# A change to a kernel

A Trainium2 kernel in raw Bass. Each change is traced through the code before it is run; then its result is given, and at the end why.

## The inputs

From the reference program:

~~~python
kernel_name = 'mk_seq_postln_d1_jaxref_r8_557d6e'
~~~

The reference program's inputs, by name, type and shape:

~~~text
L0_attn_x: float32 [8, 512, 128]
L0_attn_Wq: float32 [128, 128]
L0_attn_Wk: float32 [128, 64]
L0_attn_Wv: float32 [128, 64]
L0_attn_Wo: float32 [128, 128]
L0_attn_lambda_q1: float32 [4]
L0_attn_lambda_k1: float32 [4]
L0_attn_lambda_q2: float32 [4]
L0_attn_lambda_k2: float32 [4]
L0_attn_rms_w: float32 [8]
L0_ffn_router_w: float32 [128, 8]
L0_ffn_router_b: float32 [8]
L0_ffn_w1: float32 [8, 128, 1024]
L0_ffn_w2: float32 [8, 512, 128]
~~~

## The kernel

This version passes the check below. Parts that the changes do not touch are left out, as marked.

~~~python
import math
from contextlib import ExitStack
import numpy as np
import concourse.bass as bass
from concourse import mybir
F32 = mybir.dt.float32
BF16 = mybir.dt.bfloat16
U32 = mybir.dt.uint32
I32 = mybir.dt.int32
ALU = mybir.AluOpType
ACT = mybir.ActivationFunctionType
AX = mybir.AxisListType
B, T, E = 8, 512, 128
P = 128
H, KVH = 16, 8
HD = E // H // 2
NI = T // P
# ... lines 18 to 24 left out
MINUS_ONES = float(np.uint32(0xBF80BF80).view(np.float32))
Q_PART = [0, 0, 0, 1, 1, 2]
K_PART = [0, 1, 2, 0, 1, 0]
TERMS = len(Q_PART)
L = 64
NB = T // L
# ... lines 31 to 33 left out
SUPER = KVH // 2
# ... lines 35 to 40 left out
STEPS = [(0, 1), (2, 3), (3, 2), (4, 5), (5, 4), (6, 7), (7, 6), (8, 8)]
PIECES = [(0, 0, 256), (0, 256, T), (2, 448, T), (1, 64, 288), (1, 288, T), (4, 384, T), (3, 128, T), (5, 192, T),
          (6, 320, T), (7, 256, T)]
# ... lines 44 to 48 left out
NSLOT = B * T // SLOT + NX - 1
NTILE = B * T // P
PAD = T + SLOT
REGION = B * T + PAD
GROUP_BATCH = [B - 3, B - 2, B - 1]
FULL = [-((NX * (SLOT - 1) - T * (b + 1)) // SLOT) for b in GROUP_BATCH[:2]]
COUNT = [FULL[0], FULL[1] - FULL[0], NSLOT - FULL[1]]
FIRST = [0, FULL[0], FULL[1]]
BLOCKS = B * T // P + NX - 1 - 2 * FULL[1]
# ... lines 58 to 61 left out
WIDE = [2] * FIRST[2] + [2 if i < PAIRS else 1 for i in ORDER]
# ... lines 63 to 84 left out
TAIL_NO = {use: n for n, use in enumerate(TAIL)}
JOBS = {"weigh": (6, 10, 3), "guess": (7, 4, 5), "stats": (9, 17, 6), "choose": (11, 9, 8), "chance": (12, 0, 2),
        "place": (12, 8, 3)}
JOBS_SHORT = {"stats": (8, 9), "choose": (9, 7), "chance": (9, 12), "place": (9, 13)}
def jobs_at(g, u):
    for b in range(B - 1):
        for name, (lag, first, steps) in JOBS.items():
            if b == B - 2 and name in JOBS_SHORT:
                lag, first = JOBS_SHORT[name]
                if (SUPER * b + lag, first) == (g, u):
                    for k in range(steps):
                        yield name, b, k
            else:
                k = (g - SUPER * b - lag) * NU + u - first
# ... lines 99 to 142 left out
                    st_out += 4 if name == "v" else 1
                    st_at.append(st_out)
    return nat, st, nat_at, st_at
NAT_NO, ST_NO, NAT_OUT, ST_OUT = rings()
NAT_RING, ST_RING = 3, 4
def build(nc, xT, x, wq, wv, wo, lam, rms, router_w, router_b, w12, c_rope, c_sign, c_ident, c_mask, c_tri, c_iota,
          c_rows, c_pad, out):
    with ExitStack() as ctx:
        def sb(name, shape, dt=F32):
            return ctx.enter_context(nc.sbuf_tensor(name, shape, dt))
        def bank(name, width=512):
            return ctx.enter_context(nc.psum_tensor(name, [P, width], F32))
        def sem(name):
            return ctx.enter_context(nc.semaphore(name))
        qk_parts = nc.dram_tensor("qk_parts", (B, 2, 2, SUPER * 2, TERMS, HD // 2, 4, T), BF16).ap()
# ... lines 158 to 163 stand in the diff
        unit_h = bits[:, 1, :].rearrange("p (h m) -> p h m", h=2)
        mask_h, turned_h = (bits[:, 2 + 2 * i:4 + 2 * i, :].rearrange("p h (n t) -> p h n t", n=2) for i in range(2))
# ... lines 166 to 172 stand in the diff
        lam_s = sb("lam_s", [P, 4, HD])
        lam_p = sb("lam_p", [P, 2, HD])
        lam_d = sb("lam_d", [P, 4])
        lam_n = sb("lam_n", [P, 1])
        rms_s = sb("rms_s", [P, 1])
        rms_c = sb("rms_c", [P, 1])
        rw_s = sb("rw_s", [P, NX])
        rb_s = sb("rb_s", [P, NX])
        half = sb("half", [P, NI])
        xt_s = sb("xt_s", [P, T])
        xr = sb("xr", [P, 4, T])
        rot = sb("rot", [P, 2, T])
        rest = sb("rest", [P, 2, T])
        parts = sb("parts", [P, 2, 3, T], BF16)
        v_aug = sb("v_aug", [P, 2, KVH, NB, 32])
        qd = sb("qd", [P, 2, 2, 2, T], BF16)
        kd = sb("kd", [P, 2, 2, 2, T], BF16)
# ... lines 190 to 194 left out
        work = sb("work", [P, NU * T])
        prob = work[:, :].rearrange("p (i r t) -> p i r t", i=NC, r=2)
        ot = sb("ot", [P, T])
# ... lines 198 to 208 left out
        dt_s = sb("dt_s", [P, T])
# ... lines 210 to 215 left out
        x1t = sb("x1t", [P, T])
# ... lines 217 to 271 left out
        xr_flat = xr[:, :, :].rearrange("p i t -> p (i t)")
        xs = xr_flat[:, 0:XS].rearrange("p (n a d) -> p n a d", n=RING, a=SLOT // P)
        xst = xr_flat[:, XS:XS + 2 * SLOT].rearrange("p (n t) -> p n t", n=2)
        sa = sb("sa", [P, NF, SLOT])
        u_s = sb("u_s", [P, 2, NF, SLOT])
        ymix, ynorm = (sb(name, [P, 2, SLOT // P, E]) for name in ("ymix", "ynorm"))
        bst2 = sb("bst2", [P, SLOT // P, 6])
        bag2 = sb("bag2", [P, 2, SLOT // P, 2])
        var2 = sb("var2", [P, 2, SLOT // P])
        rstd2 = sb("rstd2", [P, 2, SLOT // P])
        shift2 = sb("shift2", [P, 2, SLOT // P])
        banks = [bank(f"bank{i}") for i in range(8)]
        nat_b, st_b, pv_b = banks[0:3], banks[3:7], banks[7]
        s_wq = sem("s_wq")
        s_wv = sem("s_wv")
# ... lines 287 to 292 stand in the diff
        s_xn = sem("s_xn")
        s_half = sem("s_half")
        s_mzero = sem("s_mzero")
        s_vzero = sem("s_vzero")
        s_lam = sem("s_lam")
        s_lexp = sem("s_lexp")
        s_won = sem("s_won")
        s_first = sem("s_first")
        s_xr = sem("s_xr")
        s_split = [sem("s_split_q"), sem("s_split_k")]
        s_written = [sem("s_written_q"), sem("s_written_k")]
        s_vaug = sem("s_vaug")
        s_qd = [sem(f"s_qd{i}") for i in range(SUPER)]
        s_kd = [sem(f"s_kd{i}") for i in range(SUPER)]
        s_nat = sem("s_nat")
# ... lines 308 to 352 left out
        def wait(eng, s, n):
            if not isinstance(n, int) or n > 0:
                eng.wait_ge(s, n)
        def nat_wait(eng, no):
            if no >= NAT_RING:
                eng.wait_ge(s_nfree, NAT_OUT[no - NAT_RING])
        def st_wait(eng, no):
            if no >= ST_RING:
                eng.wait_ge(s_sfree, ST_OUT[no - ST_RING])
# ... lines 362 to 367 left out
        def emptied(eng, name, n):
            if (name, n) in TAIL_NO:
                eng.wait_ge(s_tfree, TAIL_NO[name, n] + 1)
            elif name in FOR_DVE:
                eng.wait_ge(s_nfree, NAT_OUT[NAT_NO[name, n]])
            else:
                eng.wait_ge(s_sfree, ST_OUT[ST_NO[name, n]])
# ... lines 375 to 377 left out
        def over(a, shape, axis):
            return a.unsqueeze(axis).to_broadcast(shape)
        io_floor, io_ceil, io_j, io_row = (iota[:, 16 * i:16 * i + 16] for i in range(4))
        io_code, io_region = (iota[:, 64 + NX * i:64 + NX * i + NX] for i in range(2))
        io_upto = iota[:, 80:80 + NX * NX].rearrange("p (e f) -> p e f", e=NX)
        io_two, io_index = (iota[:, 144 + 32 * i:176 + 32 * i].rearrange("p (a k) -> p a k", a=2) for i in range(2))
        io_off = iota[:, 208:224]
        io_lane, io_p = iota[:, 224:224 + SLOT // P], iota[:, 226:227]
        io_token = iota[:, 227:227 + NTILE]
        consts = [(ident[:, :], c_ident), (wo_s[:, :], wo),
                  (lam_s[:, :, :].rearrange("p a d -> p (a d)"), lam.partition_broadcast(P)), (rms_s[:, :], rms),
                  (rw_s[:, :], router_w), (rb_s[:, :], router_b.partition_broadcast(P)),
                  (tri[:, :, :], c_tri), (iota[:, :], c_iota),
                  (row_u[:, :, :].rearrange("p j a -> p (j a)"), c_rows)]
# ... lines 392 to 403 stand in the diff
            for r in range(2):
                lo = group_of(s, r)
                eng.dma_start(dst[lo:lo + KROWS, s % 2].rearrange("p v j t -> p (v j t)"),
# ... lines 407 to 412 stand in the diff
        def _(sp):
            def max_out(s):
                wait(sp, s_sfree, ST_OUT[ST_NO["turn_max", s]])
                for j in range(2):
                    sp.dma_start(max_rows[s, :, :, :, j].rearrange("r k v q l -> (r k v) q l"),
                                 mturn[:, L * j:L * j + L]).then_inc(s_mw, 16)
            def max_in(s):
                wait(sp, s_mw, 32 * (s + 1))
                for r in range(2):
                    lo = group_of(s, r) + KROWS
                    sp.dma_start(qd[lo:lo + MAXROWS, s % 2].rearrange("p v j t -> p (v j t)"),
                                 max_rows[s, r].rearrange("k v j q l -> k (v j q l)")).then_inc(s_mrow[s % SUPER], 16)
            sp.dma_start(xt_s[:, :], xT[:, 0]).then_inc(s_xt, 16)
            def operands(s):
                b, q = s // SUPER, s % SUPER
# ... lines 428 to 442 stand in the diff
                if g + 1 < NS:
                    operands(g + 1)
                if 0 <= g - 1 < NS:
                    max_out(g - 1)
                    max_in(g - 1)
                for a in range(2):
                    if batch_of(g, a - 3):
                        write_parts(sp, batch_of(g, a - 3), a)
                b = batch_of(g, -2)
                if b and b + 1 < B:
                    wait(sp, s_sfree, ST_OUT[ST_NO["v", b]])
                    sp.dma_start(xt_s[:, :], xT[:, b + 1]).then_inc(s_xt, 16)
                for b in range(B - 1):
                    if g == SUPER * b + (CHAIN_SHORT if b == B - 2 else CHAIN)["wo"][0] + 1:
                        emptied(sp, "wo", b)
                        sp.dma_start(xn[:, :, :], x[(b + 1) * T:(b + 2) * T, :].rearrange("(i p) d -> p i d", p=P))\
                            .then_inc(s_xn, 16)
            def weights(j):
                if j in FIRST:
                    sp.wait_ge(s_es, FIRST.index(j) + 1)
                wait(sp, s_y, j - RING + 1)
                c = COLUMN[j]
                row = sp.value_load(es_i[0:1, c:c + 1], min_val=0, max_val=(NX - 1) * P)
                sp.dma_start(wbuf[:, j % RING, :], w12[bass.ds(row, P), :]).then_inc(s_wg[j % RING], 16)
            for j in range(RING):
                weights(j)
            wait(sp, s_st, ST_NO["k2", B - 1] + 1)
            for j in range(NSLOT):
                if j == RING:
                    sp.wait_ge(s_pad, 1)
                    sp.wait_ge(s_spare, 16)
                    for e in range(NX):
                        row = sp.value_load(pad_i[0:1, e:e + 1], min_val=0, max_val=SORTED_ROWS - PAD)
                        sp.dma_start(x_sorted[bass.ds(row, PAD), :], c_pad).then_inc(s_padded, 16)
                if j >= RING:
                    weights(j)
                if j in FIRST:
                    i = FIRST.index(j)
                    if i == 2:
                        wait(sp, s_padded, 16 * NX)
                    wait(sp, s_base, i + 1)
                    wait(sp, s_scat[i], 16 * NI * (1 if i else GROUP_BATCH[0] + 1))
                if j >= RING:
                    wait(sp, s_ln, ln_before(j - RING) + 1 + WIDE[j - RING])
                c = COLUMN[j]
                row = sp.value_load(base_i[0:1, c:c + 1], min_val=0, max_val=SORTED_ROWS - SLOT)
                sp.dma_start(xs[:, j % RING, 0:WIDE[j], :], x_sorted[bass.ds(row, P * WIDE[j]), :]
                             .rearrange("(a p) d -> p a d", p=P)).then_inc(s_xs[j % RING], 16)
            for par in range(2):
                sp.wait_ge(s_outs[par], outs_before(NSLOT, par))
        @block.tensor
        def _(pe):
# ... lines 495 to 498 left out
            def mask(bk, lo, h, wide, table, first, step, cols, start):
                for c in range(2):
                    pe.matmul(bk[L * c:L * c + L, :].rearrange("p (n t) -> p n t", t=L)[:, first:first + step * (wide - 1) + 1:step, cols],
                              unit_h[lo:lo + L // 2, h, :], table[lo:lo + L // 2, h, 0:wide, cols],
                              start=start, stop=True, skip_group_check=not start)
            def nat_mask(s, u):
                i = CH[u // 2]
                bk, lo = nat_bank(s, u), group_of(s, u % 2)
                first, step, wide = (NB - 1 - i, i, 2) if 0 < i < NB else (NB - 1, 1, 1)
                mask(bk, lo, 0, wide, mask_h, first, step, slice(0, L), True)
                mask(bk, lo, 1, wide, mask_h, first, step, slice(L // 2, L), False)
            def nat_part(s, u, second):
                i = CH[u // 2]
                bk, lo, wa = nat_bank(s, u), group_of(s, u % 2), L * (NB - i)
                n, cols, keys = (i - 1, slice(wa, T), T - wa) if second else (NB - 1 - i, slice(0, wa), wa)
                for c in range(2):
                    m = pe.matmul(bk[L * c:L * c + L, cols], qd[lo:lo + KROWS, s % 2, second, c, L * n:L * n + L],
# ... lines 516 to 518 left out
            def st_mask(s, u):
                i = CH[u // 2]
                bk, lo = st_bank(s, u), group_of(s, 1 - u % 2)
                step, wide = (NB - i, 2) if 0 < i < NB else (NB, 1)
                mask(bk, lo, 1, wide, turned_h, 0, step, slice(0, L), True)
                mask(bk, lo, 0, wide, turned_h, 0, step, slice(0, L // 2), False)
            def st_part(s, u, second):
                i = CH[u // 2]
                bk, lo, wa = st_bank(s, u), group_of(s, 1 - u % 2), L * (NB - i)
                n, cols, queries = (NB - i, slice(wa, T), slice(wa, T)) if second else (i, slice(0, wa), slice(L * i, T))
                for c in range(2):
                    m = pe.matmul(bk[L * c:L * c + L, cols],
                                  kd[lo:lo + KROWS + MAXROWS, s % 2, second, c, L * n:L * n + L],
                                  qd[lo:lo + KROWS + MAXROWS, s % 2, second, c, queries],
                                  start=False, stop=True, skip_group_check=True)
                return m
            def scores(g, u):
                i = CH[u // 2]
                has_nat, has_st = g < NS, 0 <= g - LAG < NS
                if has_nat:
                    if u == 0:
                        wait(pe, s_kd[g % SUPER], LOADED * (g // SUPER + 1))
                        wait(pe, s_qd[g % SUPER], LOADED * (g // SUPER + 1))
# ... lines 542 to 559 left out
            def pv(s, piece):
                kv, vb = 2 * (s % SUPER), (s // SUPER) % 2
                step, lo, hi = PIECES[piece]
                of = STEPS[step]
                wait(pe, s_sfree, ST_OUT[ST_NO["exp", s, 2 * max(of) + 1]])
                if piece == 0:
                    wait(pe, s_ot, s)
                    if s % SUPER == 0 and s:
                        wait(pe, s_sfree, ST_OUT[ST_NO["v", s // SUPER]])
                for v in range(2):
                    pos = of[v]
                    kb = CH[pos] if v == 0 else NB - CH[pos]
                    for r in range(2):
                        t = 2 * v + r
                        back = L * kb if v == 0 else 0
                        m = pe.matmul(pv_b[32 * t:32 * t + 32, lo:hi], v_aug[:, vb, kv + v, kb, :],
# ... lines 576 to 585 stand in the diff
                                  stop=True)
                return m
            def project_v(bk):
                for i in range(NI):
                    m = pe.matmul(bk[:, L * i:L * i + L], xt_s[:, i * P:(i + 1) * P], wv_s[:, :], start=True, stop=True)
                return m
            def use(name, n):
                bk, done, no, _ = place(name, n)
                if (name, n) in TAIL_NO:
                    wait(pe, s_tfree, no)
                elif name in FOR_DVE:
                    nat_wait(pe, no)
                else:
                    st_wait(pe, no)
                if name == "turn_max":
                    wait(pe, s_msp, 4 * (n + 1))
                    m = pe.transpose(bk[0:96, 0:P // 2].bitcast(BF16),
                                     msplit[:, :, :, :].rearrange("p c k q -> p (c k q)"), ident_b[:, :])
                elif name == "turn_ot":
                    wait(pe, s_const, ALL_CONST)
                    wait(pe, s_ot, n + 1)
                    for i in range(NI):
                        m = pe.transpose(bk[:, i * P:(i + 1) * P], ot[:, i * P:(i + 1) * P], ident[:, :])
                elif name == "turn_attn":
                    wait(pe, s_post, 4 * n + 4)
                    for i in range(NI):
                        m = pe.transpose(bk[:, i * P:(i + 1) * P],
                                         dn[:, 16 * i:16 * i + 16, :].rearrange("p n v -> p (n v)"), ident[:, :])
                elif name == "wo":
                    pe.wait_ge(s_won, 1)
                    emptied(pe, "turn_attn", n)
                    for i in range(NI):
                        m = pe.matmul(bk[:, i * P:(i + 1) * P], dt_s[:, i * P:(i + 1) * P], wo_n[:, :],
                                      start=True, stop=True)
                elif name == "turn_x1":
                    wait(pe, s_x1, 4 * n + 4)
                    for i in range(NI):
                        m = pe.transpose(bk[:, i * P:(i + 1) * P], x1_all[:, NI * n + i, 0:E], ident[:, :])
                elif name == "router":
                    emptied(pe, "turn_x1", n)
                    for i in range(NI):
                        m = pe.matmul(bk[:, i * P:(i + 1) * P].rearrange("p (c e) -> p c e", e=NX),
                                      x1t[:, i * P:(i + 1) * P], over(rw_s[:, :], [P, P // NX, NX], 1),
                                      start=True, stop=True)
                elif name == "rank":
                    wait(pe, s_rt, RT_STEPS * n + 8)
                    own = bk[:, 0:NI * NX].rearrange("p (i e) -> p i e", i=NI)
                    pe.matmul(own, tri[:, 0, :], chosen[:, n % 2, :, :], start=True, stop=True)
                    for i in range(NI - 1):
                        shape = [P, NI - 1 - i, NX]
                        m = pe.matmul(own[:, i + 1:NI, :], tri[:, 1, :], over(chosen[:, n % 2, i, :], shape, 1),
                                      start=False, stop=True, skip_group_check=True)
                    if n:
                        m = pe.matmul(own, tri[:, 1, :], over(cnt[:, n, :], [P, NI, NX], 1), start=False, stop=True,
                                      skip_group_check=True)
                    if n in GROUP_BATCH:
                        m = pe.matmul(bk[:, NI * NX:NI * NX + NX], tri[:, 1, :], cnt[:, n + 1, :], start=True, stop=True)
                elif name == "v":
                    m = project_v(bk)
                else:
# ... lines 646 to 660 stand in the diff
                for t in range(NC):
                    for u in (2 * t, 2 * t + 1):
                        scores(g, u)
                    for name, n in uses(g, t):
                        use(name, n)
                    if 0 <= g - LAG < NS:
                        for piece in PV_AT.get(t, []):
                            pv(g - LAG, piece)
                    if 0 <= g - LAG - 1 < NS:
                        for piece in PV_TAIL_AT.get(t, []):
                            pv(g - LAG - 1, piece)
            def turn_x(j):
                k, n = j // RING, j % RING
                if j == 0:
                    wait(pe, s_sfree, ST_OUT[-1])
                wait(pe, s_xs[n], 16 * (k + 1))
                wait(pe, s_xst, j)
                for a in range(WIDE[j]):
                    m = pe.transpose(banks[4][:, a * P:(a + 1) * P], xs[:, n, a, 0:E], ident[:, :])
                m.then_inc(s_xturn, 1)
            def hidden(j, between=None):
# ... lines 682 to 686 left out
                for f in range(NF):
                    wait(pe, s_u, NF * (j - 1) + f + 1)
                    for h in range(2):
                        m = pe.matmul(banks[f][:, h * SLOT:h * SLOT + P * WIDE[j]],
# ... lines 691 to 695 left out
            def down(j):
# ... lines 697 to 700 left out
                for a in range(WIDE[j]):
                    for f in range(NF):
                        m = pe.matmul(banks[5 + n % 2][:, a * P:(a + 1) * P],
# ... lines 704 to 724 left out
            down(2)
            hidden(4)
            turn_x(5)
            down(3)
            hidden(5)
            turn_x(6)
            down(4)
            hidden(6)
            turn_x(7)
            down(5)
            for j in range(FIRST[2], NSLOT):
                hidden(j)
                if j + 1 < NSLOT:
                    turn_x(j + 1)
                down(j - 1)
# ... lines 740 to 748 stand in the diff
                no = ST_NO["exp", s, u]
                wait(act, s_st, no + 1)
                if s:
                    piece = max(n for n in range(NPV) if pos in STEPS[PIECES[n][0]])
                    wait(act, s_pv, NPV * (s - 1) + piece + 1)
                nc.scalar.activation(prob[:, pos, r, :], st_b[no % ST_RING][:, :], ACT.Exp,
                                     scale=HD ** -0.5).then_inc(s_sfree, 1)
            def take_v(src, bn, done):
                for j in range(2):
                    for h in range(2):
                        nc.scalar.activation(v_aug[L * j:L * j + L, bn % 2, :, h:NB:2, VW * j:VW * j + 2 * HD],
                                             src[L * h:L * h + L, 0:NI * L]
                                             .rearrange("p (i k v) -> p k i v", k=KVH, v=2 * HD),
                                             ACT.Copy).then_inc(done, 1)
            def take(name, n):
                if name in FOR_DVE:
                    return
                bk, done, no, free = place(name, n)
                wait(act, done, no + 1)
                if name == "v":
                    wait(act, s_pv, NPV * SUPER * (n - 1))
                    take_v(bk, n, s_sfree)
                    return
                if name == "turn_max":
                    wait(act, s_mw, 32 * n)
                    dst, src = mturn[:, :], bk[0:96, 0:P // 2].bitcast(BF16)
                elif name == "turn_ot":
# ... lines 776 to 778 left out
                    dst = on_s[:, :, 2 * q:2 * q + 2, :, :].rearrange("p i k r c -> p i (k r) c")
                    src = bk[:, :].rearrange("p (i t c) -> p i t c", i=NI, t=4)[:, :, :, 0:2 * VW]
                elif name == "turn_attn":
                    if n:
                        emptied(act, "wo", n - 1)
                    dst, src = dt_s[:, :], bk[:, :]
                elif name[0] in "qk":
                    a, cols = "qk".index(name[0]), HALF[len(name) - 1]
                    wait(act, s_split[a], 4 * n)
                    dst, src = rot[:, a, cols], bk[:, cols]
                else:
                    if n:
                        emptied(act, "router", n - 1)
                    dst, src = x1t[:, :], bk[:, :]
                nc.scalar.activation(dst, src, ACT.Copy).then_inc(free, 1)
            def chances(b):
                wait(act, s_rt, RT_STEPS * b + 2)
                wait(act, s_rt, RT_STEPS * (b - 1) + 9)
                nc.scalar.activation(chance[:, :, :].rearrange("p i e -> p (i e)"),
                                     less[:, :, :].rearrange("p i e -> p (i e)"), ACT.Exp).then_inc(s_rexp, 1)
            def take_ot(s):
                wait(act, s_pv, NPV * (s + 1))
                nc.scalar.activation(ot[:, :], pv_b[:, :], ACT.Copy).then_inc(s_ot, 1)
            def part(a, k):
                if k == 0:
                    wait(act, s_first, a + 1)
# ... lines 805 to 822 stand in the diff
            nc.scalar.dma_start(xn[:, :, :], x[0:T, :].rearrange("(i p) d -> p i d", p=P)).then_inc(s_xn, 16)
            act.wait_ge(s_lam, 2)
            nc.scalar.activation(lam_d[:, 2:4], lam_d[:, 0:2], ACT.Exp).then_inc(s_lexp, 1)
            for g in range(PHASES):
                for t in range(NC):
                    if t == 2 and 0 <= g - LAG - 1 < NS:
                        take_ot(g - LAG - 1)
                    if 0 <= g - LAG < NS:
                        exp(g - LAG, 2 * t)
                        exp(g - LAG, 2 * t + 1)
                    for name, n in uses(g, t):
                        take(name, n)
                    b = chain_at("chances", g, t)
                    if b is not None:
                        chances(b)
# ... lines 838 to 845 left out
            def silu(j):
                for f in range(NF):
# ... lines 848 to 851 left out
                    nc.scalar.activation(sa[:, f, 0:P * WIDE[j]], banks[f][:, 0:P * WIDE[j]], ACT.Silu).then_inc(s_silu, 1)
# ... lines 853 to 870 left out
        def _(pool):
            pool.memset(half[:, :], -0.5).then_inc(s_half, 1)
            pool.memset(kd[:, :, :, :, :].rearrange("p n v j t -> p (n v j t)").bitcast(F32), MINUS_ONES)\
                .then_inc(s_kminus, 1)
            pool.memset(v_aug[:, :, :, :, :].rearrange("p b k n v -> p (b k n v)"), 0.0).then_inc(s_vzero, 1)
            for j in range(2):
                pool.wait_ge(s_vzero, j + 1)
                pool.memset(v_aug[L * j:L * j + L, :, :, :, VW * j + 2 * HD:VW * j + VW]
                            .rearrange("p b k n v -> p (b k n) v"), 1.0).then_inc(s_vzero, 1)
            def turn(bn, i):
                wait(pool, s_xt, 16 * (bn + 1))
                if i == 0 and bn > 1:
                    wait(pool, s_st, ST_NO["k2", bn - 1] + 1)
                nc.gpsimd.tensor_tensor(xr[:, i, :], xt_s[:, :], rope[:, i, :], ALU.mult).then_inc(s_xr, 1)
            def split(bn, a, k):
                wait(pool, s_split[a], 4 * bn + k)
# ... lines 887 to 893 stand in the diff
                    m = nc.gpsimd.tensor_tensor(rest[:, a, :], rot[:, a, :], parts[:, a, 0, :], ALU.subtract)
                elif k == 2:
                    m = nc.gpsimd.tensor_copy(parts[:, a, 1, :], rest[:, a, :])
                else:
                    m = nc.gpsimd.tensor_tensor(parts[:, a, 2, :], rest[:, a, :], parts[:, a, 1, :], ALU.subtract)
                m.then_inc(s_split[a], 1)
            def split_max(s):
                src = mt[:, s % 2, :, :, :].rearrange("p r v q -> p r (v q)")
                n = 4 * s
                wait(pool, s_mt, 2 * (s + 1))
                if s:
                    wait(pool, s_sfree, ST_OUT[ST_NO["turn_max", s - 1]])
                nc.gpsimd.tensor_copy(msplit[:, :, 0, :], src).then_inc(s_msp, 1)
                wait(pool, s_msp, n + 1)
                nc.gpsimd.tensor_tensor(mrest[:, :, :], src, msplit[:, :, 0, :], ALU.subtract).then_inc(s_msp, 1)
# ... lines 909 to 956 left out
                wait(pool, s_rstd, 2 * b + 2)
                for i in range(NI):
                    nc.gpsimd.tensor_scalar(x1_all[:, NI * b + i, 0:E], res[:, i, :], bag[:, i, 0:1], rstd[:, i:i + 1],
                                            ALU.subtract, ALU.mult).then_inc(s_x1, 1)
            def sort(b):
                wait(pool, s_x1, NI * (b + 1))
                pool.wait_ge(s_zero, 3)
                wait(pool, s_rt, RT_STEPS * b + 10)
                wait(pool, s_pos, b + 1)
                if b == B - 1:
                    wait(pool, s_padded, 16 * NX)
                for n in range(NI * b, NI * b + NI):
                    nc.gpsimd.indirect_dma_start(out=x_sorted,
                                                 out_offset=bass.IndirectOffsetOnAxis(pos_u[:, n:n + 1], 0),
# ... lines 971 to 976 stand in the diff
                        split_max(g - 1)
                    for a in range(2):
                        b = batch_of(g, a - 3)
                        if b and t < 4:
                            split(b, a, t)
                    b = batch_of(g, -4)
                    if b and t < 4:
                        turn(b, t)
                    b = batch_of(g, 6)
                    if b is not None:
                        if t == 6:
                            over_total(b)
                        if t == 7:
                            difference(b)
# ... lines 991 to 1029 left out
                spread(j)
                scatter(j - 1)
            scatter(NSLOT - 3)
            spread(NSLOT - 2)
            spread(NSLOT - 1)
            scatter(NSLOT - 2)
            scatter(NSLOT - 1)
        @block.vector
        def _(dve):
            V = nc.vector
            V.memset(cnt[:, 0, :], 0.0).then_inc(s_zero, 1)
            V.memset(last[:, NX:NX + 1], 0.0).then_inc(s_zero, 1)
            V.memset(row0[:, NX:NX + 1], float(NX * REGION)).then_inc(s_mzero, 1)
            V.memset(row02[:, :, NX:NX + 1], float(NX * REGION)).then_inc(s_mzero, 1)
            def first_rest(a, k):
# ... lines 1045 to 1059 stand in the diff
                    first_rest(a, k)
            NH = NI * KVH * 2
            def head_constants():
                dve.wait_ge(s_const, ALL_CONST)
                V.tensor_tensor(lam_p[:, :, :], lam_s[:, 0:4:2, :], lam_s[:, 1:4:2, :], ALU.mult).then_inc(s_lam, 1)
                dve.wait_ge(s_lam, 1)
                V.tensor_reduce(lam_d[:, 0:2], lam_p[:, :, :], AX.X, ALU.add).then_inc(s_lam, 1)
                dve.wait_ge(s_lexp, 1)
                V.tensor_scalar(lam_n[:, :], lam_d[:, 3:4], lam_d[:, 2:3], -LAMBDA_INIT, ALU.subtract, ALU.add)\
                    .then_inc(s_lam, 1)
                V.tensor_scalar(rms_c[:, :], rms_s[:, :], (1.0 - LAMBDA_INIT) * math.sqrt(2 * HD), None, ALU.mult)\
                    .then_inc(s_lam, 1)
                dve.wait_ge(s_lam, 4)
                V.tensor_scalar(wo_n[:, :], wo_s[:, :], rms_c[:, 0:1], None, ALU.mult).then_inc(s_won, 1)
                V.tensor_copy(x1_all[:, :, E + 1].bitcast(U32), io_token).then_inc(s_zero, 1)
# ... lines 1075 to 1093 left out
            def weigh(b, k):
                if k < 2:
                    emptied(dve, "turn_ot", SUPER * b + SUPER - 1)
                    i = slice(NI // 2 * k, NI // 2 * k + NI // 2)
# ... lines 1098 to 1117 left out
            def take(name, n):
                if name not in FOR_DVE:
                    return
                bk, done, no, free = place(name, n)
                wait(dve, done, no + 1)
                if name == "wo":
                    wait(dve, s_xn, 16 * (n + 1))
                    wait(dve, s_x1, 4 * n)
                    V.tensor_tensor(res[:, :, :], bk[:, :].rearrange("p (i d) -> p i d", i=NI), xn[:, :, :],
                                    ALU.add).then_inc(free, 1)
                elif name == "router":
                    wait(dve, s_rt, RT_STEPS * n)
                    V.tensor_tensor(logit[:, :, :], bk[:, :].rearrange("p (i d) -> p i d", i=NI)[:, :, 0:NX],
                                    over(rb_s[:, :], BT, 1), ALU.add).then_inc(free, 1)
                else:
                    if n in GROUP_BATCH:
                        V.tensor_copy(total[:, n - GROUP_BATCH[0], :], bk[:, NI * NX:NI * NX + NX]).then_inc(s_total, 1)
                    V.tensor_tensor(coded[:, :, :], bk[:, 0:NI * NX].rearrange("p (i e) -> p i e", i=NI),
# ... lines 1136 to 1340 left out
            def take_x(j):
                wait(dve, s_xturn, j + 1)
                wait(dve, s_h, NF * (j - 1))
                V.tensor_copy(xst[:, j % 2, 0:P * WIDE[j]], banks[4][:, 0:P * WIDE[j]]).then_inc(s_xst, 1)
            def mix(j):
# ... lines 1346 to 1355 left out
                for a in range(w):
                    V.scalar_tensor_tensor(ymix[:, par, a, :], banks[5 + par][:, a * P:(a + 1) * P],
# ... lines 1358 to 1368 left out
            def gate(j, blocks=range(NF), turn_next=True):
                for f in blocks:
# ... lines 1371 to 1375 left out
                    cols = P * WIDE[j]
                    V.tensor_tensor(u_s[:, j % 2, f, 0:cols], sa[:, f, 0:cols], banks[f][:, SLOT:SLOT + cols], ALU.mult)\
# ... lines 1378 to 1421 left out
def kernel(L0_attn_x, L0_attn_Wq, L0_attn_Wk, L0_attn_Wv, L0_attn_Wo, L0_attn_lambda_q1, L0_attn_lambda_k1,
           L0_attn_lambda_q2, L0_attn_lambda_k2, L0_attn_rms_w, L0_ffn_router_w, L0_ffn_router_b, L0_ffn_w1,
           L0_ffn_w2):
    import ml_dtypes
    import concourse.bacc as bacc
    from concourse.bass_utils import run_bass_kernel_spmd
    f = np.float32
    x = np.ascontiguousarray(L0_attn_x).reshape(B * T, E)
    f2, su, r, d2, v, j = np.meshgrid(range(2), range(SUPER), range(2), range(HD // 2), range(2), range(2), indexing="ij")
    kv = 2 * su + v
    d = 2 * d2 + f2
    q_col = (((2 * kv + r) * 2 + j) * HD + d).ravel()
    q_swap = (((2 * kv + r) * 2 + j) * HD + (d ^ 2)).ravel()
    k_col = ((kv * 2 + j) * HD + d).ravel()
    k_swap = ((kv * 2 + j) * HD + (d ^ 2)).ravel()
    Wq, Wk, w2 = np.asarray(L0_attn_Wq), np.asarray(L0_attn_Wk), np.asarray(L0_ffn_w2)
    inv_freq = 1.0 / 10000.0 ** (np.arange(0, HD, 2, dtype=f) / HD)
# ... lines 1439 to 1445 stand in the diff
    pair = np.where(k16 < PAIRS, k16, PAIRS + (k16 - PAIRS) // 2)
    half = np.where(k16 < PAIRS, 0, (k16 - PAIRS) % 2)
    index = np.concatenate([pair, np.where(k16 < PAIRS - 1, NX, COUNT[2] - 1 - k16)])
    two = np.concatenate([(k16 + 1) * SLOT - P + 0.5, k16 * SLOT + 0.5])
    iota = np.concatenate([(k16 + 1) * SLOT - 0.5, k16 * SLOT + 0.5, k16, k16 * SLOT, NX - np.arange(NX),
                           np.arange(NX) * REGION, upto, two, index, half * P + pair * SLOT]).astype(f)
    lanes = np.arange(P)[:, None] + P * np.arange(SLOT // P)[None, :]
    rows = np.arange(B * T, dtype=f).reshape(NTILE, P).T
    iota = np.concatenate([np.broadcast_to(iota, (P, iota.size)), lanes.astype(f), np.arange(P, dtype=f)[:, None],
                           rows], 1)
    spare = B * T + (np.arange(NSLOT)[None, :, None] * SLOT + lanes[:, None, :]).reshape(P, -1)
    row = np.arange(P)[:, None, None, None] % (L // 2) + L // 2 * np.arange(2)[None, :, None, None]
    col = np.broadcast_to(np.arange(L), (P, 2, 2, L))
    unit = (row[:, :, 0] == np.arange(L)).astype(f).reshape(P, 1, P)
    causal, turned = (np.where(m, MASKED, 0.0).reshape(P, 2, P) for m in (col > row, row > col))
    arrays = {
        "xT": x.T.reshape(P, B, T), "x": x, "wq": np.stack([Wq[:, q_col], Wq[:, q_swap], Wk[:, k_col], Wk[:, k_swap]], 1),
        "wv": np.asarray(L0_attn_Wv), "wo": np.asarray(L0_attn_Wo),
        "lam": np.concatenate([np.asarray(a) for a in (L0_attn_lambda_q1, L0_attn_lambda_k1, L0_attn_lambda_q2,
                                                       L0_attn_lambda_k2)]),
        "rms": np.tile(np.asarray(L0_attn_rms_w), H)[:, None],
# ... lines 1467 to 1473 stand in the diff
        "c_pad": np.zeros((PAD, XW), f),
    }
    arrays = {"in_" + k: np.ascontiguousarray(v) for k, v in arrays.items()}
    nc = bacc.Bacc("TRN2", target_bir_lowering=False, num_devices=1)
    args = [nc.dram_tensor(k, v.shape, mybir.dt.from_np(v.dtype), kind="ExternalInput").ap()
            for k, v in arrays.items()]
    args.append(nc.dram_tensor("out_dram", (B * T + NSLOT * SLOT, E), F32, kind="ExternalOutput").ap())
    build(nc, *args)
    got = run_bass_kernel_spmd(nc, [arrays], core_ids=[0])
    return got.results[0]["out_dram"][0:B * T].reshape(B, T, E)
~~~

## The check

Each version is built for the chip and then run in the instruction-level simulator with its race detector on. The run must end, and the outputs must be finite and agree with the reference within bounds. A version can fail by a data race, a semaphore race, a deadlock, NaN or inf, wrong values, a read of memory that it has not written, or a refusal by the build. The simulator fills memory that was never written with NaN and refuses most reads of bytes that still belong to an earlier tile.

## Change 1, to the kernel above

~~~diff
--- before.py
+++ after.py
@@ -158,6 +158,7 @@
         max_rows = nc.dram_tensor("max_rows", (NS, 2, 3, 2, 2, NB, L), BF16).ap()
         x_sorted = nc.dram_tensor("x_sorted", (SORTED_ROWS, XW), F32).ap()
         rope = sb("rope", [P, 4, T])
+        spread_s = sb("spread_s", [P, T + 4 * P], BF16)
         ident = sb("ident", [P, P])
         bits = sb("bits", [P, 6, P], BF16)
         ident_b = bits[:, 0, :]
@@ -166,7 +167,7 @@
         tri = sb("tri", [P, 2, P], BF16)
         iota = sb("iota", [P, 4 * 16 + 2 * NX + NX * NX + 5 * 16 + SLOT // P + 1 + NTILE])
         wq_s = sb("wq_s", [P, 4, P])
-        sign = sb("sign", [P, 2, P])
+        sign = sb("sign", [P, P])
         wv_s = sb("wv_s", [P, KVH * 2 * HD])
         wo_s = sb("wo_s", [P, P])
         wo_n = sb("wo_n", [P, P])
@@ -287,6 +288,9 @@
         s_bits = sem("s_bits")
         s_sign = sem("s_sign")
         s_rope = sem("s_rope")
+        s_spread = sem("s_spread")
+        s_early = sem("s_early")
+        s_rows = sem("s_rows")
         s_const = sem("s_const")
         s_kminus = sem("s_kminus")
         s_xt = sem("s_xt")
@@ -392,12 +396,17 @@
         ALL_CONST = 16 * len(consts)
         TERMS_OF = [sorted(enumerate(parts_of), key=lambda of: of[1]) for parts_of in (Q_PART, K_PART)]
         PART_DONE = [1, 3, 4]
+        ROPE_ORDER, ROPE_BANK = [0, 2, 1, 3], [2, 3, 5, 6]
         HALF = [slice(0, T // 2), slice(T // 2, T)]
+        def write_part(eng, bn, a, only, done=None):
+            wait(eng, s_split[a], 4 * bn + PART_DONE[only])
+            for term, part in TERMS_OF[a]:
+                if part == only:
+                    eng.dma_start(qk_parts[bn, a, :, :, term].rearrange("f x d w t -> (f x) (d w) t"),
+                                  parts[:, a, part, :]).then_inc(done or s_written[a], 16)
         def write_parts(eng, bn, a):
-            for term, part in TERMS_OF[a]:
-                wait(eng, s_split[a], 4 * bn + PART_DONE[part])
-                eng.dma_start(qk_parts[bn, a, :, :, term].rearrange("f x d w t -> (f x) (d w) t"),
-                              parts[:, a, part, :]).then_inc(s_written[a], 16)
+            for part in range(len(PART_DONE)):
+                write_part(eng, bn, a, part)
         def group_of(s, r):
             return L * (s % SUPER // 2) + L // 2 * r
         def load_rows(eng, dst, s, a, done):
@@ -407,6 +416,9 @@
                               qk_parts[s // SUPER, a, :, 2 * (s % SUPER) + r].rearrange("f m d w t -> (m d) f (w t)"))\
                     .then_inc(done, 16)
         STORED = 16 * TERMS
+        EARLY = 16 * K_PART.count(0)
+        def written(a, batches):
+            return STORED * batches - (EARLY if a and batches else 0)
         LOADED = 16 * 2
         MAXED = 16 * 2
         @block.sync
@@ -428,15 +440,17 @@
                 if s >= SUPER:
                     wait(sp, s_st, ST_NO["exp", s - SUPER, NU - 1] + 1)
                 for a, dst, done in ((1, kd, s_kd), (0, qd, s_qd)):
-                    wait(sp, s_written[a], STORED * (b + 1))
-                    load_rows(sp, dst, s, a, done[q])
-            sp.wait_ge(s_xr, 4)
+                    if s or a:
+                        wait(sp, s_written[a], written(a, b + 1))
+                        load_rows(sp, dst, s, a, done[q])
             sp.dma_start(bits[:, :, :], c_mask).then_inc(s_bits, 16)
             write_parts(sp, 0, 0)
+            write_part(sp, 0, 1, 2)
+            sp.wait_ge(s_kminus, 1)
+            sp.wait_ge(s_early, EARLY)
+            operands(0)
             sp.wait_ge(s_first, 3)
             sp.dma_start(xt_s[:, :], xT[:, 1]).then_inc(s_xt, 16)
-            sp.wait_ge(s_kminus, 1)
-            operands(0)
             for g in range(PHASES):
                 if g == 2:
                     sp.dma_start(x_sorted[NX * REGION:SORTED_ROWS, :], c_pad).then_inc(s_spare, 16)
@@ -576,10 +590,15 @@
                                       prob[:, pos, r, lo - back:hi - back],
                                       start=piece == 0, stop=True, skip_group_check=True)
                 m.then_inc(s_pv, 1)
-            def project(a, bk, cols):
+            def project(a, bk, cols, first=False):
+                if first:
+                    wait(pe, s_xr, 2)
                 for c in range(4):
                     lo, f = 32 * c, c // 2
                     pe.matmul(bk[lo:lo + 32, cols], wq_s[:, 2 * a, lo:lo + 32], xr[:, 2 * f, cols], start=True, stop=False)
+                if first:
+                    wait(pe, s_xr, 4)
+                    wait(pe, s_sign, 16 + a + 1)
                 for c in range(4):
                     lo, f = 32 * c, c // 2
                     m = pe.matmul(bk[lo:lo + 32, cols], wq_s[:, 2 * a + 1, lo:lo + 32], xr[:, 2 * f + 1, cols], start=False,
@@ -646,15 +665,18 @@
                     wait(pe, s_xr, 4 * (n + 1))
                     m = project("qk".index(name[0]), bk, HALF[len(name) - 1])
                 m.then_inc(done, 1)
+            pe.wait_ge(s_rope, 16)
+            for n, i in enumerate(ROPE_ORDER):
+                pe.matmul(banks[ROPE_BANK[n]][:, :], spread_s[0:12, T + P * i:T + P * i + P], spread_s[0:12, 0:T],
+                          start=True, stop=True).then_inc(s_spread, 1)
             pe.wait_ge(s_wq, 16)
-            pe.wait_ge(s_sign, 2 + 16)
-            pe.wait_ge(s_xr, 4)
             for a in range(2):
-                project(a, banks[a], slice(0, T)).then_inc(s_first, 1)
+                project(a, banks[a], slice(0, T), True).then_inc(s_first, 1)
             pe.wait_ge(s_wv, 16)
             project_v(banks[4]).then_inc(s_first, 1)
             pe.wait_ge(s_bits, 16)
             pe.wait_ge(s_vaug, 4)
+            pe.wait_ge(s_rows, 4)
             for a in range(2):
                 pe.wait_ge(s_split[a], 2)
             for g in range(PHASES):
@@ -740,9 +762,9 @@
             down(NSLOT - 1)
         @block.scalar
         def _(act):
+            nc.scalar.dma_start(spread_s[0:12, :], c_rope).then_inc(s_rope, 16)
             nc.scalar.dma_start(wq_s[:, :, :], wq).then_inc(s_wq, 16)
-            nc.scalar.dma_start(sign[:, :, :], c_sign).then_inc(s_sign, 16)
-            nc.scalar.dma_start(rope[:, :, :], c_rope).then_inc(s_rope, 16)
+            nc.scalar.dma_start(sign[:, :], c_sign).then_inc(s_sign, 16)
             nc.scalar.dma_start(wv_s[:, :], wv).then_inc(s_wv, 16)
             def exp(s, u):
                 pos, r = u // 2, 1 - u % 2
@@ -805,18 +827,18 @@
                 wait(act, s_split[a], 2 * k)
                 nc.scalar.activation(parts[:, a, k, :], (banks[a][:, :], rest[:, a, :])[k], ACT.Copy)\
                     .then_inc(s_split[a], 1)
-            part(0, 0)
-            part(0, 1)
-            part(1, 0)
-            for term, of in TERMS_OF[1]:
-                if term == 1:
-                    part(1, 1)
-                wait(act, s_split[1], PART_DONE[of])
-                act.dma_start(qk_parts[0, 1, :, :, term].rearrange("f x d w t -> (f x) (d w) t"), parts[:, 1, of, :])\
-                    .then_inc(s_written[1], 16)
+            for n, i in enumerate(ROPE_ORDER):
+                wait(act, s_xr, n + 1)
+                nc.scalar.activation(rope[:, i, :], banks[ROPE_BANK[n]][:, :], ACT.Copy).then_inc(s_rows, 1)
+            for a in range(2):
+                for k in range(2):
+                    part(a, k)
+            write_part(act, 0, 1, 1)
             act.wait_ge(s_first, 3)
             act.wait_ge(s_vzero, 3)
             take_v(banks[4], 0, s_vaug)
+            wait(act, s_written[0], STORED)
+            load_rows(act, qd, 0, 0, s_qd[0])
             act.wait_ge(s_qd[0], LOADED)
             for dst, src in consts:
                 nc.scalar.dma_start(dst, src).then_inc(s_const, 16)
@@ -887,7 +909,9 @@
                 if k == 0:
                     wait(pool, s_sfree, ST_OUT[ST_NO[("q2", "k2")[a], bn]])
                 if k != 1:
-                    wait(pool, s_written[a], STORED * bn)
+                    wait(pool, s_written[a], written(a, bn))
+                if a and k == 0 and bn == 1:
+                    pool.wait_ge(s_early, EARLY)
                 if k == 0:
                     m = nc.gpsimd.tensor_copy(parts[:, a, 0, :], rot[:, a, :])
                 elif k == 1:
@@ -971,6 +995,8 @@
                                                  in_=x1_all[:, n, :], in_offset=None)\
                         .then_inc(s_scat[max(0, b - GROUP_BATCH[0])], 16)
             pool.wait_ge(s_vzero, 3)
+            write_part(pool, 0, 1, 0, s_early)
+            pool.wait_ge(s_rows, 4)
             for g in range(PHASES):
                 for t in range(NC):
                     if t == 0 and 0 <= g - 1 < NS:
@@ -1045,15 +1071,17 @@
                 wait(dve, s_split[a], 2 * k + 1)
                 src, dst = ((banks[a][:, :], rest[:, a, :]), (rest[:, a, :], parts[:, a, 2, :]))[k]
                 V.tensor_tensor(dst, src, parts[:, a, k, :], ALU.subtract).then_inc(s_split[a], 1)
-            dve.wait_ge(s_sign, 16)
-            dve.wait_ge(s_wq, 16)
+            dve.wait_ge(s_xt, 16)
             for a in range(2):
-                V.tensor_tensor(wq_s[:, 2 * a + 1, :], wq_s[:, 2 * a + 1, :], sign[:, 0, :], ALU.mult)\
+                for n in (2 * a, 2 * a + 1):
+                    dve.wait_ge(s_spread, n + 1)
+                    V.tensor_tensor(xr[:, ROPE_ORDER[n], :], xt_s[:, :], banks[ROPE_BANK[n]][:, :], ALU.mult)\
+                        .then_inc(s_xr, 1)
+                if a == 0:
+                    dve.wait_ge(s_sign, 16)
+                    dve.wait_ge(s_wq, 16)
+                V.tensor_tensor(wq_s[:, 2 * a + 1, :], wq_s[:, 2 * a + 1, :], sign[:, :], ALU.mult)\
                     .then_inc(s_sign, 1)
-            dve.wait_ge(s_rope, 16)
-            dve.wait_ge(s_xt, 16)
-            for i in range(4):
-                V.tensor_tensor(xr[:, i, :], xt_s[:, :], rope[:, i, :], ALU.mult).then_inc(s_xr, 1)
             V.memset(mr[:, :, :, :, :].rearrange("p a r i n -> p (a r i n)"), -BIG).then_inc(s_mzero, 1)
             for a in range(2):
                 for k in range(2):
@@ -1439,7 +1467,11 @@
     freqs = np.outer(np.arange(T, dtype=f), inv_freq)
     cos, sin = np.cos(freqs).astype(f).T, np.sin(freqs).astype(f).T
     rope = np.stack([cos[0], sin[0], cos[1], sin[1]])
-    sign = np.where(d.ravel() < 2, 1, -1)[None, None, :]
+    high = rope.astype(ml_dtypes.bfloat16)
+    middle = (rope - high.astype(f)).astype(ml_dtypes.bfloat16)
+    low = (rope - high.astype(f) - middle.astype(f)).astype(ml_dtypes.bfloat16)
+    to_rows = np.repeat(np.tile(np.eye(4), (3, 1)), P, 1).astype(ml_dtypes.bfloat16)
+    sign = np.where(d.ravel() < 2, 1, -1)[None, :]
     before = (np.arange(P)[:, None] < np.arange(P)[None, :]).astype(f)
     k16 = np.arange(16)
     upto = (np.arange(NX)[None, :] <= np.arange(NX)[:, None]).ravel()
@@ -1467,7 +1499,8 @@
         "router_w": np.asarray(L0_ffn_router_w), "router_b": np.asarray(L0_ffn_router_b),
         "w12": np.concatenate([np.asarray(L0_ffn_w1), w2.reshape(NX, NF, P, E).transpose(0, 2, 1, 3)
                                .reshape(NX, P, NF * E)], 2).reshape(NX * P, 3 * FFN),
-        "c_rope": np.broadcast_to(rope, (P,) + rope.shape), "c_sign": np.broadcast_to(sign, (P, 2, P)).astype(f), "c_ident": np.eye(P, dtype=f),
+        "c_rope": np.concatenate([np.concatenate([high, middle, low]), to_rows], 1),
+        "c_sign": np.broadcast_to(sign, (P, P)).astype(f), "c_ident": np.eye(P, dtype=f),
         "c_mask": np.concatenate([np.eye(P)[:, None], unit, causal, turned], 1).astype(ml_dtypes.bfloat16),
         "c_tri": np.stack([before, np.ones((P, P), f)], 1).astype(ml_dtypes.bfloat16), "c_iota": iota,
         "c_rows": spare.astype(np.uint32),
~~~

### Trace

1. Hunks in order.
 - SBUF: new `spread_s` [P, T+4P] BF16; `sign` shrinks to [P, P].
 - Semaphores `s_spread`, `s_early`, `s_rows` are added.
 - `ROPE_ORDER`, `ROPE_BANK` and `write_part` are added; `write_parts` is rebuilt on it.
 - `EARLY` and `written` are added.
 - SP: `operands(0)` skips the qd load, its `s_xr` wait goes, and it writes k part 2.
 - PE: `project` gets `first`; four spread matmuls go to banks 2, 3, 5, 6; an `s_rows` wait is added.
 - ACT: loads `spread_s`, copies rope rows out of PSUM, writes k part 1, loads qd for s=0.
 - Pool: `split` waits change; it writes k part 0 and waits on `s_rows`.
 - DVE: builds `xr` from PSUM, with the sign multiply in between.
 - Host: `c_rope` becomes 12 rows, `c_sign` becomes (P, P).

2. Shapes and values. `high`, `middle` and `low` are each 4×512 in bfloat16, stacked to 12×512. `np.repeat(np.tile(np.eye(4), (3, 1)), P, 1)` is 12×512. `c_rope` is therefore 12×1024, which fits `spread_s[0:12, :]`. In the matmul, the stationary slice for i is [12,128], with ones in rows i, 4+i and 8+i. Every output partition gets high+middle+low of rope row i, three 8-bit pieces of a 24-bit significand added in fp32. Both operands are bf16 in SBUF from partition 0, and the 512 fp32 outputs are one PSUM bank, the limit the Trainium skill gives. `d.ravel()` has 2·4·2·2·2·2 = 128 entries, so `c_sign` is 128×128. The values hold.

3. Does each `xr` row meet the right bank? PE fills n=0..3 as (row 0, bank 2), (2, 3), (1, 5), (3, 6), each incrementing `s_spread`. DVE waits `n + 1` and uses the same two lists. For a=0 it runs n=0,1; for a=1, n=2,3. `s_xr` at 2 means rows 0 and 2, exactly `xr[:, 2 * f, cols]`; at 4 it adds rows 1 and 3 for `2 * f + 1`. Each DVE multiply has one PSUM input, which is legal. Rows match.

4. Can `s_sign` be met wrongly? DVE waits 16 before its first increment, so the DMA has supplied all 16. PE waits 17 for a=0 and 18 for a=1, matching wq_s[:,1] and wq_s[:,3]. PE may read wq_s[:,0] while DVE writes wq_s[:,1]; these are different bytes, and `s_wq` 16 precedes both.

5. Do engines collide in a PSUM bank? ACT copies bank `ROPE_BANK[n]` after `wait(act, s_xr, n + 1)`, when DVE has completed its read of it. PE wrote that bank before DVE started. During that time PE uses banks 0, 1 and later 4. Phase use of banks 2, 3, 5, 6 waits on `pe.wait_ge(s_rows, 4)`; banks 0 and 1 wait on `s_split` ≥ 2 and bank 4 on `s_vaug` 4. Each early bank is therefore drained before reuse.

6. Who writes `rope` before Pool reads it? ACT writes four rows, incrementing `s_rows` to 4. Pool's `turn` runs only in the phase loop, behind `pool.wait_ge(s_rows, 4)`. Its `s_xr` increments start at batch 1, so no wait on values 1 to 4 can be met by Pool early.

7. The removed SP wait on `s_xr`: is xt_s overwritten too soon? SP reloads it after `s_first` 3. That follows PE's `s_xr` 4 wait and `project_v`, so all DVE and PE reads are complete. `bits` has no earlier writer and needs no such wait. Pool's write of `xr` for batch 1 waits for `s_xt` 32, so it follows PE's reads too.

8. Storage counts. TERMS=6, STORED=96. K_PART holds three 0s, two 1s and one 2, so EARLY=48. For k batch 0, ACT adds 32 for part 1, SP adds 16 for part 2: 48 on `s_written[1]`; Pool adds 48 on `s_early`. `written(1, 1)` = 96−48 = 48. After batch 1, 48+96=144 = `written(1, 2)`. At batch 7's load, `written(1, 8)` = 768−48 = 720 = 48+7·96. For q, `written(0, b)` stays 96b, and SP posts six DMAs. All waits demand full totals, as several DMAs sharing a semaphore require under the Trainium skill's DMA rule.

9. Is kd loaded from unfinished DRAM? SP passes `s_kminus` 1, `s_early` 48, then `s_written[1]` 48 in `operands(0)`. All six k terms have landed. Later SP loads follow in program order after those waits.

10. The qd load moved to ACT: `wait(act, s_written[0], STORED)` requires all 96. The two DMAs raise `s_qd[0]` to 32, which PE and ACT await. Batch 1's `s_written[0]` increments cannot come early, because its `rot` rows come through ACT's phase loop, after this wait. SP's next load for q=0, s=4, waits on PE's s=0 work, which waited on `s_qd[0]`. The reuse is ordered.

11. Are the k parts overwritten while being read? Pool's `split(1, 1, 0)` overwrites parts[:,1,0] after `pool.wait_ge(s_early, EARLY)` and `s_written[1]` 48. k=2 and k=3 overwrite parts 1 and 2 after `written(a, bn)`. From bn=2 on, all six terms are on `s_written[1]`, so the `bn == 1` test is enough.

12. Deadlock trace at startup. ACT's DMA feeds `s_rope`, PE spreads, DVE makes `xr`, ACT copies four rows. DVE's sign waits depend only on ACT DMAs issued before any ACT wait. PE then projects to `s_first` 1, 2, 3. ACT `part(0,0)` gives split 1, DVE rest gives 2, `part(0,1)` gives 3, DVE gives 4; the k sequence is the same. DVE's loop order (0,0), (0,1), (1,0), (1,1) matches ACT's. Pool needs only its own memsets and `s_split[1]` 1 for its k part 0 stores, and after them `s_rows` 4 from ACT's copies. SP needs split 4 for both and Pool's and ACT's stores. ACT's qd load needs SP's q stores, which SP issues before waiting on anything from ACT later than `part`. ACT's k part 1 store is issued before that qd wait. There is no cycle.

13. Space: `spread_s` adds 2048 B per partition, `sign` gives back 512 B, net 1536 B. The full list of SBUF allocations is left out, so the total cannot be formed. Other uses of `sign` in left-out lines cannot be seen either; the printed use took only `sign[:, 0, :]`.

14. Weighing. No fault follows from the printed lines. The riskiest new access is the kd load from DRAM with its terms written by three queues; `sp.wait_ge(s_early, EARLY)` with the `written(1, 1)` wait closes it. The residual risk is space. The forecast is a pass.

Verdict before the run: it passes the check (chance of passing: 86 in 100).

### Result

The version passed the check. It also gave the right result on a Trainium2 chip.

## Why change 1 passed

A near version failed with a data race:

~~~text
PsumBankConflict: PSUM bank conflict (core 0): Activation READ(bank2) and the earlier DVE READ(bank2) both use PSUM bank 2, partitions 0-31, and nothing orders them: the earlier instruction is DVE instruction #5 and engine Activation is only synchronized with DVE instructions through #0.
Prior Instruction I-18352 : DVE TensorTensor wait:S[s_spread]>=1 out=[dt.float32@xr_set:[[2048, 128], [1, 512]]] in=[dt.float32@xt_s_set:[[512, 128], [1, 512]], dt.float32@bank2_set:[[512, 128], [1, 512]]] op=AluOpType.mult  update:S[s_xr]++1
[cut]
~~~

From that version to this one (the hunks that bear on the fault; 7 others are left out):

~~~diff
--- before.py
+++ after.py
@@ -824,5 +829,5 @@
                     .then_inc(s_split[a], 1)
             for n, i in enumerate(ROPE_ORDER):
-                wait(act, s_spread, n + 1)
+                wait(act, s_xr, n + 1)
                 nc.scalar.activation(rope[:, i, :], banks[ROPE_BANK[n]][:, :], ACT.Copy).then_inc(s_rows, 1)
             for a in range(2):
~~~

The near version broke at the rope copy. DVE and ACT both read the same spread banks: DVE in `V.tensor_tensor(xr[:, ROPE_ORDER[n], :], xt_s[:, :], banks[ROPE_BANK[n]][:, :], ALU.mult)`, ACT in the copy to `rope[:, i, :]`.

In this version ACT runs `wait(act, s_xr, n + 1)` first. DVE increments `s_xr` once per row in the same `ROPE_ORDER`, so value n+1 means DVE's read of that bank has completed.

The near version had `wait(act, s_spread, n + 1)` there. That ordered ACT only after PE's matmul, which also releases DVE. The message names that pair: Activation READ(bank2) against I-18352, the DVE TensorTensor waiting `S[s_spread]>=1` and updating `s_xr`; "nothing orders them".

The deciding rule comes from the message and from the skill page on PSUM: two engines may not access one bank and quadrant at once, and reads against reads count. The page reports ScalarE-read with VectorE-read raising `PSUM_COLLISION` on trn2. No chip run of the near version is shown.

Change 1 also moves batch 0's k part 0 stores from ACT to Pool and counts them on `s_early`. The printed message does not mention that change, so which fault it answers, if any, is not shown.

The trace in hindsight. Step 5 decided it: it quotes `wait(act, s_xr, n + 1)` and says it holds "when DVE has completed its read of it", the order the near version lacked.

Recounted: EARLY 48, STORED 96, k batch 0 gives 32+16=48, `written(1, 2)` 144, `written(1, 8)` 720, net SBUF 2048−512=1536 B. All agree.



Step 13 rested on left-out allocations; the pass settles that the build has space. Step 14 ranked the kd load riskiest, whereas the near version broke at the bank read; its line there was already closed in step 5.

To carry over. When a change lets a second engine read a PSUM bank, check that its wait is on the other reader's completion, not just on the matmul that filled the bank: two reads of one bank and quadrant conflict too.
